# A change to a kernel

A Trainium2 kernel in raw Bass. Each change is traced through the code before it is run; then its result is given, and at the end why.

## The inputs

From the reference program:

~~~python
kernel_name = 'mk_metaformer_d1_conv_nchw512_r2_175e06'
~~~

The reference program's inputs, by name, type and shape:

~~~text
x: float32 [2, 256, 32, 32]
L0_conv_q_w1: float32 [128, 256]
L0_conv_q_g1: float32 [128]
L0_conv_q_b1: float32 [128]
L0_conv_q_w2: float32 [128, 128]
L0_conv_q_g2: float32 [128]
L0_conv_q_b2: float32 [128]
L0_conv_k_w1: float32 [128, 512]
L0_conv_k_g1: float32 [128]
L0_conv_k_b1: float32 [128]
L0_conv_k_w2: float32 [128, 128]
L0_conv_k_g2: float32 [128]
L0_conv_k_b2: float32 [128]
L0_conv_v_w: float32 [128, 512]
L0_conv_v_g: float32 [128]
L0_conv_v_b: float32 [128]
L0_conv_o_w: float32 [256, 128]
L0_conv_o_g: float32 [256]
L0_conv_o_b: float32 [256]
L0_ffn_Wg: float32 [256, 8]
L0_ffn_W1: float32 [8, 256, 1024]
L0_ffn_b1: float32 [8, 1024]
L0_ffn_W2: float32 [8, 1024, 256]
L0_ffn_b2: float32 [8, 256]
~~~

## The kernel

This version passes the check below. Parts that the changes do not touch are left out, as marked.

~~~python
from contextlib import ExitStack
import concourse.bass as bass
from concourse import mybir
F32 = mybir.dt.float32
F32R = mybir.dt.float32r
I32 = mybir.dt.int32
U32 = mybir.dt.uint32
ALU = mybir.AluOpType
ACT = mybir.ActivationFunctionType
AX = mybir.AxisListType
P = 128
B, C, N = 2, 256, 1024
TC = 128
KC = C // P
TOK = B * N
NBLK = TOK // P
UNIT = 512
UNITS = TOK // UNIT
BLKU = UNIT // P
E, H = 8, 1024
HJ = H // P
MBLK = TOK // P
LEAST = 2
BLOCKS = 2 * TOK // P + LEAST * E
TMAX = BLOCKS // 2
WIDE = 3
TILE = WIDE * P
TILES = TMAX + 3
SLOTS = TILES * WIDE
HALF = NBLK // 2
ROW = C + E
RING = 4
WCOLS = KC * H + HJ * C
PIECE = WCOLS // HJ
SCALE = float(TC) ** -0.5
CHAN_EPS, TOK_EPS, GATE_EPS = 1e-6, 1e-5, 1e-6
def metaformer_kernel(nc, x_tok_d, q1_d, q2_d, k1_d, k2_d, v_d, o_d, aff_d, og_d, ob_d,
                      wg_d, w1_d, b1_d, w2_d, b2_d, out_d):
    ctx = ExitStack()
    with ctx:
        def sb(name, shape, dt=F32, stack=ctx):
            return stack.enter_context(nc.sbuf_tensor(name, shape, dt))
        def sem(name):
            return ctx.enter_context(nc.semaphore(name))
        xs_d = nc.dram_tensor("xn_rows", (TOK, ROW), F32, kind="Internal").ap()
# ... lines 46 to 66 left out
        aff = sb("aff", [P, 10])
        w_g = sb("w_g", [P, KC, E])
        b1t = sb("b1t", [P, E * HJ])
        x1 = sb("x1", [P, NBLK, C])
        xn2 = sb("xn2", [P, NBLK, ROW])
        w_raw0 = sb("w_raw0", [P, WCOLS])
        with ExitStack() as s:
            xt2 = sb("xt2", [P, NBLK, KC, P], stack=s)
        w_raw = [w_raw0, sb("w_raw1", [P, WCOLS])]
        with ExitStack() as s:
            x_cn = sb("x_cn", [P, KC, TOK], stack=s)
            expx = [sb(f"expx{i}", [P, N], stack=s) for i in range(2)]
# ... lines 79 to 92 left out
            pt_hi = [sb(f"pt_hi{i}", [P, N // P, UNIT], F32R, s) for i in range(2)]
            pt_lo = [sb(f"pt_lo{i}", [P, N // P, UNIT], F32R, s) for i in range(2)]
        s_w = ctx.enter_context(ExitStack())
        w_hi = [sb(f"w_hi{i}", [P, WCOLS], F32R, s_w) for i in range(2)]
        w_lo = [sb(f"w_lo{i}", [P, WCOLS], F32R, s_w) for i in range(2)]
        with ExitStack() as s:
            qk = [[sb(f"{n}{b}", [P, N], F32R, s) for n in ("q_hi", "q_lo", "k_hi", "k_lo")] for b in range(B)]
            vt = [[sb(f"{n}{b}", [P, N // P, TC], F32R, s) for n in ("vt_hi", "vt_lo")] for b in range(B)]
# ... lines 101 to 106 left out
        h_hi = sb("h_hi", [P, HJ, TILE], F32R, s_t)
        h_lo = sb("h_lo", [P, HJ, TILE], F32R, s_t)
        x_hi = sb("x_hi", [P, KC, TILE], F32R, s_t)
        x_lo = sb("x_lo", [P, KC, TILE], F32R, s_t)
        b2b = sb("b2b", [P, E * C], stack=s_t)
        sb("pad", [P, 4 * TOK + 2 * NBLK * TC + 2 * N - (RING + 2 * HJ + 2 * KC) * TILE - E * C], stack=s_t)
        score_next = sb("score_next", [P, WIDE, E])
        score = sb("score", [P, WIDE, E])
# ... lines 115 to 123 left out
        y_sum = sb("y_sum", [P, WIDE, C], stack=s_y2)
        y_out = sb("y_out", [P, WIDE, C], stack=s_y2)
# ... lines 126 to 164 left out
        before = sb("before", [P, 2, E + 1])
# ... lines 166 to 172 left out
        flags = sb("flags", [1, E])
        bounds = sb("bounds", [1, 2, E], I32)
# ... lines 175 to 189 left out
        banks = ctx.enter_context(nc.psum_tensor("banks", [P, 8, 512], F32))
        x_loaded = [sem(f"x_loaded{u}") for u in range(UNITS)]
        wq_loaded = sem("wq_loaded")
        conv_loaded = sem("conv_loaded")
        bias_loaded = sem("bias_loaded")
        w_loaded = [sem(f"w_loaded{i}") for i in range(2)]
        consts_made = sem("consts_made")
        ones_made = sem("ones_made")
        pool_step = sem("pool_step")
# ... lines 199 to 257 left out
        bounds_ready = sem("bounds_ready")
# ... lines 259 to 261 left out
        x_gathered = sem("x_gathered")
# ... lines 263 to 268 left out
        gelu_done = sem("gelu_done")
# ... lines 270 to 275 left out
        y_added = sem("y_added")
# ... lines 277 to 280 left out
        whi_done = sem("whi_done")
        w_split = sem("w_split")
        block = ctx.enter_context(nc.Block())
        PROJ = ([(kind, b + i) for b in (0, 2) for kind in ("q1", "q2") for i in range(2)]
                + [(kind, b + i) for b in (0, 2) for kind, i in
                   (("k1", 0), ("v", 0), ("k1", 1), ("v", 1), ("k2", 0), ("k2", 1))])
        AT = {item: n for n, item in enumerate(PROJ)}
        GROUPS = NBLK // BLKU
        CTX_BANK = [6, 6, 6, 0]
        O_BANK = [7, 7, 7, 7, 1, 2, 3, 1]
        XT_BANK = [7, 7, 7, 5, 6, 7, 0, 5]
        LG_BANK, RANK_BANK, INV_BANK, TABLE_BANK = (4, 3), (2, 1), 6, 7
        TURN_BANK = [4, 6, 4, 6]
        DVE_NORMS = 2
        POOL_HOTS = 6
        O_STEP = [9, 10, 14, 15]
        def expert_bounds(eng, e):
            word = eng.value_load(bounds[0:1, 0, e:e + 1], min_val=4, max_val=4 * TMAX + 3)
            return word // 4, word % 4 // 2, word % 2
        def load_expert(sp, e):
            raw = w_raw[e % 2]
            sp.dma_start(raw[:, 0:KC * H].rearrange("p (k h) -> p k h", k=KC),
                         w1_d[e].rearrange("(k p) h -> p k h", p=P)).then_inc(w_loaded[e % 2], 16)
            sp.dma_start(raw[:, KC * H:].rearrange("p (j d) -> p j d", j=HJ),
                         w2_d[e].rearrange("(j p) d -> p j d", p=P)).then_inc(w_loaded[e % 2], 16)
        @block.sync
        def _(sp):
            def load_rows(u):
                sp.dma_start(x1[:, u * BLKU:(u + 1) * BLKU, :],
                             x_tok_d[u * UNIT:(u + 1) * UNIT, :].rearrange("(p j) c -> p j c", j=BLKU)
                             ).then_inc(x_loaded[u], 16)
            load_rows(0)
            load_rows(1)
            sp.dma_start(w_q1[:, :, :], q1_d.rearrange("(k p) o -> p k o", p=P)).then_inc(wq_loaded, 16)
            load_rows(2)
            load_rows(3)
            sp.dma_start(w_q2[:, :], q2_d).then_inc(wq_loaded, 16)
            sp.dma_start(aff[:, :], aff_d).then_inc(wq_loaded, 16)
            for dst, src in ((w_k1, k1_d), (w_v, v_d), (w_g, wg_d)):
                sp.dma_start(dst[:, :, :], src.rearrange("(k p) o -> p k o", p=P)).then_inc(conv_loaded, 16)
            for dst, src in ((w_k2, k2_d), (w_o, o_d),
                             (og, og_d.partition_broadcast(P)), (ob, ob_d.partition_broadcast(P))):
                sp.dma_start(dst[:, :], src).then_inc(conv_loaded, 16)
            sp.dma_start(b1t[:, :], b1_d).then_inc(bias_loaded, 16)
            load_expert(sp, 0)
            sp.wait_ge(pv_ready, GROUPS)
            sp.dma_start(b2b[:, :], b2_d.partition_broadcast(P)).then_inc(bias_loaded, 16)
            def store_rows(half):
                sp.wait_ge(xn2_ready, (4, 12)[half])
                sp.wait_ge(xn2_more, 4)
                sp.wait_ge(scores_ready, half + 1)
                sp.dma_start(xs_d[half * HALF * P:(half + 1) * HALF * P, :]
                             .rearrange("(u p j) c -> p u (j c)", p=P, j=BLKU),
                             xn2[:, half * HALF:(half + 1) * HALF, :].rearrange("p (u j) c -> p u (j c)", j=BLKU)
                             ).then_inc(xs_stored, 16)
            store_rows(0)
            sp.wait_ge(x1_ready, NBLK)
            sp.dma_start(out_d[0:TOK, :].rearrange("(u p j) c -> p u (j c)", p=P, j=BLKU),
                         x1[:, :, :].rearrange("p (u j) c -> p u (j c)", j=BLKU)).then_inc(x1_stored, 16)
            store_rows(1)
            sp.wait_ge(lg_ready, NBLK // 2)
            load_expert(sp, 1)
            for e in range(2, E):
                sp.wait_ge(w_split, HJ * (e - 1))
                if e == 2:
                    sp.wait_ge(x_gathered, 16 * WIDE)
                load_expert(sp, e)
        @block.gpsimd
        def _(pool):
            pool.memset(ident[:, :], 0.0).then_inc(pool_step, 1)
            pool.memset(below[:, :], -1.0).then_inc(pool_step, 1)
# ... lines 352 to 378 left out
            def row_norm(u):
                pool.wait_ge(rstd_ready, u + 1)
                for i in range(u * BLKU + DVE_NORMS, (u + 1) * BLKU):
                    pool.tensor_scalar(xn2[:, i, 0:C], x1[:, i, :], mv1[:, i, 0:1], rstd1[:, i:i + 1],
                                       ALU.subtract, ALU.mult).then_inc(normed_more, 1)
# ... lines 384 to 388 left out
            def then(ins):
                steps[0] += 1
                ins.then_inc(newton_step, 1)
                pool.wait_ge(newton_step, steps[0])
# ... lines 393 to 402 left out
            def token_norm(g):
                pool.wait_ge(nmr_ready, g + 1)
                for i in range(g * BLKU + 2, (g + 1) * BLKU):
                    pool.tensor_scalar(xn2[:, i, 0:C], x1[:, i, :], rstd_i[:, i:i + 1].bitcast(F32), nmr[:, i:i + 1],
                                       ALU.mult, ALU.add).then_inc(xn2_more, 1)
            def expert_scores(half):
                pool.wait_ge(norm_ready, half + 1)
                then(pool.tensor_tensor(topg[:, :, :], topp[:, :, :].rearrange("p i k -> p k i"),
                                        g2[:, :].unsqueeze(1).broadcast_to([P, 2, HALF]), ALU.mult))
                then(pool.tensor_tensor(scored[:, :, :, :], hot_e[:, :, :, :],
                                        topg[:, :, :].unsqueeze(3).broadcast_to([P, 2, HALF, E]), ALU.mult))
                pool.tensor_tensor(xn2[:, half * HALF:(half + 1) * HALF, C:], scored[:, 0, :, :], scored[:, 1, :, :],
                                   ALU.add).then_inc(scores_ready, 1)
            def w_low(k):
                c = slice(k * PIECE, (k + 1) * PIECE)
                pool.wait_ge(whi_done, k + 1)
                pool.tensor_tensor(w_lo[0][:, c], w_raw[0][:, c], w_hi[0][:, c].bitcast(F32),
                                   ALU.subtract).then_inc(w_split, 1)
            def row_hots(half):
                pool.wait_ge(rq_ready, half + 1)
                if half:
                    pool.wait_ge(inv_ready, half)
                for i in range(POOL_HOTS):
                    pool.tensor_scalar(hot_r[:, 0, i, :], iota_r[:, :], rf[:, 0, i:i + 1], None, ALU.is_equal
                                       ).then_inc(hot_r_ready, 1)
# ... lines 428 to 441 left out
            def gather(n):
                pool.tensor_copy(idx_in[:, :], row_in[:, bass.ds(n, 1), :].rearrange("p a w -> p (a w)")
                                 ).then_inc(idx_in_set, 1)
                pool.wait_ge(idx_in_set, n + 1)
                pool.sem_inc(gathers_begun, 1)
                for i in range(WIDE):
                    pool.indirect_dma_start(xg[:, i, :], None, xs_d,
                                            bass.IndirectOffsetOnAxis(ap=idx_in[:, i:i + 1], axis=0)
                                            ).then_inc(x_gathered, 16)
            def keep_scores(n):
                pool.wait_ge(x_gathered, (n + 1) * (16 * WIDE))
                pool.sem_inc(scores_begun, 1)
                pool.tensor_copy(score_next[:, :, :], xg[:, :, C:]).then_inc(scores_kept, 1)
            def move_scores(n):
                pool.wait_ge(scores_kept, n + 1)
                pool.sem_inc(scores_begun, 1)
                pool.tensor_copy(score[:, :, :], score_next[:, :, :]).then_inc(scores_moved, 1)
            pool.wait_ge(slots_ready, 1)
            pool.wait_ge(xs_stored, 32)
            gather(0)
            pool.wait_ge(bounds_ready, 2)
            t0, odd0 = 0, 0
            keep_scores(0)
            move_scores(0)
            pool.wait_ge(xg_turned, 1)
            gather(1)
            pool.wait_ge(slots_ready, 2)
            pool.wait_ge(x1_stored, 16)
            def tile(t, e, block, width):
                pool.wait_ge(scores_moved, t + 1)
                keep_scores(t + 1)
                pool.wait_ge(scores_kept, t + 2)
                pool.wait_ge(xg_turned, t + 2)
                gather(t + 2)
                pool.wait_ge(y_added, block * 16 + 16)
                pool.tensor_copy(idx_out[:, :], row_out[:, bass.ds(t, 1), :].rearrange("p a w -> p (a w)")
                                 ).then_inc(idx_out_set, 1)
                pool.wait_ge(idx_out_set, t + 1)
                pool.sem_inc(y_free, 1)
                pool.wait_ge(y_weighted, t + 2)
                pool.sem_inc(adds_begun, 1)
                for i in range(width):
                    pool.indirect_dma_start(out_d, bass.IndirectOffsetOnAxis(ap=idx_out[:, i:i + 1], axis=0),
                                            y_out[:, i, :], None, compute_op=ALU.add).then_inc(y_added, 16)
                move_scores(t + 1)
            for e in range(E):
                t1, odd, more = expert_bounds(pool, e)
                odd1 = pool.value_load(bounds[0:1, 1, e:e + 1], min_val=0, max_val=E)
                with pool.If(odd):
                    tile(t0, e, t0 * 2 + odd0, WIDE)
                with pool.Else():
                    tile(t0, e, t0 * 2 + odd0, 2)
                with pool.If(more):
                    with pool.Fori(t0 + 1, t1) as t:
                        tile(t, e, t * 2 + odd1, 2)
                t0 = t1
                odd0 = odd1
            pool.wait_ge(y_added, t1 * 32 + odd1 * 16 + 16)
            pool.wait_ge(x_gathered, (t1 + 2) * (16 * WIDE))
        @block.scalar
        def _(act):
            act.wait_ge(consts_made, 13)
            act.activation(warm[:, :], eps_c[:, :], ACT.Sqrt)
            def root(u):
                act.wait_ge(var_ready, BLKU * (u + 1))
                act.activation(rstd1[:, u * BLKU:(u + 1) * BLKU], mv1[:, u * BLKU:(u + 1) * BLKU, 1], ACT.Sqrt,
                               bias=eps_c[:, :]).then_inc(std_ready, 1)
            def channels(u):
                act.wait_ge(xn_turned, u + 1)
                act.activation(x_cn[:, :, u * UNIT:(u + 1) * UNIT], banks[:, TURN_BANK[u]:TURN_BANK[u] + 2, :],
                               ACT.Copy).then_inc(xcn_ready, 1)
            def take(kind, u):
                n = AT[kind, u]
# ... lines 515 to 528 left out
            def vt_high(u):
                act.wait_ge(vt_ready, u + 1)
                act.activation(vt[u // 2][0][:, u % 2 * BLKU:(u % 2 + 1) * BLKU, :],
                               banks[:, 5 + u % 2, :].rearrange("p (i c) -> p i c", i=BLKU), ACT.Copy
                               ).then_inc(vt_hi_done, 1)
            def global_exp(b):
                act.wait_ge(gmax_ready, b + 1)
                for k in range(KC):
                    if b:
                        act.wait_ge(gvec_ready, b)
                    act.activation(expx[k][:, :], x_cn[:, k, b * N:(b + 1) * N],
                                   ACT.Exp, bias=gmax[:, b, k:k + 1], accum_out=gsum[:, b, k:k + 1]
                                   ).then_inc(gexp_ready, 1)
# ... lines 542 to 566 left out
            def exp_row(r):
                act.wait_ge(rmax_ready, r + 1)
                if r >= 2:
                    act.wait_ge(t_ready, 2 * (r - 1))
                act.activation(prob[r % 2][:, :].rearrange("p (h m) -> p h m", h=2),
                               banks[:, 2 * (r % 2):2 * (r % 2) + 2, :], ACT.Exp, bias=rneg[:, r:r + 1], scale=SCALE,
                               accum_out=rsum[:, r:r + 1]).then_inc(exp_done, 1)
            def pt_high(r, h):
                g, i = divmod(r, BLKU)
                act.wait_ge(t_ready, 2 * r + h + 1)
                if g >= 2:
                    act.wait_ge(pv_ready, g - 1)
                act.activation(pt_hi[g % 2][:, 4 * h:4 * h + 4, i * P:(i + 1) * P],
                               banks[:, 4 + h, :].rearrange("p (m n) -> p m n", m=4), ACT.Copy
                               ).then_inc(pt_hi_done, 1)
            act.wait_ge(k_split, UNITS)
            def ctx_high(g):
                act.wait_ge(pv_ready, g + 1)
                if g:
                    act.wait_ge(o_ready, 2 * g)
                act.activation(ctx_hi[:, :], banks[:, CTX_BANK[g], :], ACT.Copy).then_inc(ctx_hi_done, 1)
            def token_norm(g):
                act.wait_ge(nmr_ready, g + 1)
                for i in range(g * BLKU, (g + 1) * BLKU if g >= 2 else g * BLKU + 2):
                    act.activation(xn2[:, i, 0:C], x1[:, i, :], ACT.Identity, bias=nmr[:, i:i + 1],
                                   scale=rstd_i[:, i:i + 1].bitcast(F32)).then_inc(xn2_ready, 1)
            def xt_copy(i):
                act.wait_ge(xt_ready, i + 1)
                act.activation(xt2[:, 2 * i:2 * i + 2, :, :],
                               banks[:, XT_BANK[i], :].rearrange("p (i k n) -> p i k n", i=2, k=KC), ACT.Copy
                               ).then_inc(xt_copied, 1)
            def gate_exp(half):
                act.wait_ge(shifted, 2 * half + 2)
                if half:
                    act.wait_ge(norm_ready, half)
                act.activation(gate[:, :, :], low[:, :, :], ACT.Exp).then_inc(expd, 1)
            def w_high(k):
                act.wait_ge(pv_ready, GROUPS)
                act.wait_ge(w_loaded[0], 32)
                c = slice(k * PIECE, (k + 1) * PIECE)
                act.activation(w_hi[0][:, c], w_raw[0][:, c], ACT.Copy).then_inc(whi_done, 1)
            def row_hots(half):
                act.wait_ge(r_neg_ready, half + 1)
                if half:
                    act.wait_ge(inv_ready, half)
                for i in range(HALF):
                    n = half * HALF + i
                    if n >= 2:
                        act.wait_ge(hot_r_more, n - 1)
                    act.activation(apart[:, n % 2, :], iota_r[:, :], ACT.Abs, bias=r_neg[:, i:i + 1]
                                   ).then_inc(r_apart, 1)
                    if i:
                        act.wait_ge(r_apart, n)
                        act.activation(hot_r[:, 1, i - 1, :], apart[:, (n - 1) % 2, :], ACT.Relu, bias=ones[:, 0:1],
                                       scale=-1.0).then_inc(hot_r_more, 1)
                act.wait_ge(r_apart, (half + 1) * HALF)
                act.activation(hot_r[:, 1, HALF - 1, :], apart[:, (HALF - 1) % 2, :], ACT.Relu, bias=ones[:, 0:1],
                               scale=-1.0).then_inc(hot_r_more, 1)
# ... lines 625 to 656 left out
            act.wait_ge(inv_ready, 2)
            act.activation(slot_t[:, :], banks[:, INV_BANK, 0:P], ACT.Copy).then_inc(inv_taken, 1)
            act.activation(warm[:, :], eps_c[:, :], ACT.Gelu)
            def x_high(n):
                act.wait_ge(xg_turned, n + 1)
                act.activation(x_hi[:, :, :], banks[:, 6:8, 0:TILE], ACT.Copy
                               ).then_inc(xhi_done, 1)
            def tile(t, e, width, split):
                w = width * P
                for j in range(HJ):
                    act.wait_ge(l1_ready, t * HJ + (j + 1))
                    act.wait_ge(h_split, t * HJ + (j + 1))
                    bias = b1t[:, e * HJ + j:e * HJ + j + 1]
                    act.activation(h_raw[j % RING][:, 0:w], banks[:, j % RING, 0:w], ACT.Gelu, bias=bias)
                    act.wait_ge(l2_done, t * HJ + (j + 1))
                    act.activation(h_hi[:, j, 0:w], banks[:, j % RING, 0:w], ACT.Gelu, bias=bias
                                   ).then_inc(gelu_done, 1)
                    if split and e + 1 < E:
                        if j == 0:
                            act.wait_ge(w_loaded[(e + 1) % 2], 32 * ((e + 1) // 2 + 1))
                            act.wait_ge(l2_done, t * HJ + HJ)
                        c = slice(j * PIECE, (j + 1) * PIECE)
                        if j == HJ - 1:
                            x_high(t + 1)
                        act.activation(w_hi[(e + 1) % 2][:, c], w_raw[(e + 1) % 2][:, c], ACT.Copy
                                       ).then_inc(whi_done, 1)
                if not (split and e + 1 < E):
                    x_high(t + 1)
            act.sem_inc(gelu_done, RING)
            act.wait_ge(bounds_ready, 2)
            experts = [expert_bounds(act, e) for e in range(E)]
            t0 = 0
            x_high(0)
            act.wait_ge(bias_loaded, 32)
            for e in range(E):
                t1, odd, more = experts[e]
                with act.If(odd):
                    tile(t0, e, WIDE, True)
                with act.Else():
                    tile(t0, e, 2, True)
                with act.If(more):
                    with act.Fori(t0 + 1, t1) as t:
                        tile(t, e, 2, False)
                t0 = t1
        @block.vector
        def _(dve):
            steps = [0]
            def then(ins):
                steps[0] += 1
                ins.then_inc(dve_step, 1)
                dve.wait_ge(dve_step, steps[0])
# ... lines 708 to 716 left out
            def row_stats(u):
                dve.wait_ge(x_loaded[u], 16)
                for i in range(u * BLKU, (u + 1) * BLKU):
                    dve.bn_stats(bst1[:, i, :], x1[:, i, :]).then_inc(dve_step, 1)
                steps[0] += BLKU
                for n, i in enumerate(range(u * BLKU, (u + 1) * BLKU)):
                    dve.wait_ge(dve_step, steps[0] - BLKU + n + 1)
                    dve.bn_aggr(mv1[:, i, :], bst1[:, i, :]).then_inc(var_ready, 1)
# ... lines 725 to 732 left out
            def global_max(b):
                dve.wait_ge(xcn_ready, 2 * b + 2)
                then(dve.tensor_reduce(gmax[:, b, :], x_cn[:, :, b * N:(b + 1) * N], AX.X, ALU.max))
                dve.tensor_scalar(gmax[:, b, :], gmax[:, b, :], -1.0, None, ALU.mult).then_inc(gmax_ready, 1)
# ... lines 737 to 744 left out
            def global_bias(b):
                dve.wait_ge(gproj_ready, b + 1)
                dve.tensor_scalar(kbias[:, b:b + 1], banks[:, 4, 2 * b:2 * b + 1], aff[:, 4:5], aff[:, 5:6],
                                  ALU.mult, ALU.add).then_inc(dve_step, 1)
                dve.tensor_scalar(vbias[:, b:b + 1], banks[:, 4, 2 * b + 1:2 * b + 2], aff[:, 8:9], aff[:, 9:10],
                                  ALU.mult, ALU.add).then_inc(gbias_ready, 1)
                steps[0] += 1
            def split(kind, u, raw, done):
                hi, lo = qk[u // 2][0:2] if kind == "q2" else qk[u // 2][2:4]
                dve.wait_ge(proj_out, AT[kind, u] + 1)
                c = slice(u % 2 * UNIT, (u % 2 + 1) * UNIT)
                then(dve.tensor_copy(hi[:, c], raw[u % 2][:, :]))
                dve.tensor_tensor(lo[:, c], raw[u % 2][:, :], hi[:, c].bitcast(F32), ALU.subtract).then_inc(done, 1)
            def vt_low(u):
                dve.wait_ge(vt_hi_done, u + 1)
                c = slice(u % 2 * BLKU, (u % 2 + 1) * BLKU)
                hi, lo = vt[u // 2]
                dve.tensor_tensor(lo[:, c, :], banks[:, 5 + u % 2, :].rearrange("p (i c) -> p i c", i=BLKU),
                                  hi[:, c, :].bitcast(F32), ALU.subtract).then_inc(vt_split, 1)
            def row_max(r):
                dve.wait_ge(s_ready, r + 1)
                then(dve.tensor_reduce(rmax[:, r:r + 1], banks[:, 2 * (r % 2):2 * (r % 2) + 2, :], AX.XY, ALU.max))
                dve.tensor_scalar(rneg[:, r:r + 1], rmax[:, r:r + 1], -SCALE, None, ALU.mult).then_inc(rmax_ready, 1)
# ... lines 768 to 788 left out
            def pt_low(r, h):
                g, i = divmod(r, BLKU)
                dve.wait_ge(pt_hi_done, 2 * r + h + 1)
                c = pt_hi[g % 2][:, 4 * h:4 * h + 4, i * P:(i + 1) * P]
                dve.tensor_tensor(pt_lo[g % 2][:, 4 * h:4 * h + 4, i * P:(i + 1) * P],
                                  banks[:, 4 + h, :].rearrange("p (m n) -> p m n", m=4), c.bitcast(F32),
                                  ALU.subtract).then_inc(pt_split, 1)
# ... lines 796 to 897 left out
            def column_hot(half, n):
                k, i = divmod(n, HALF)
                b = half * HALF + i
                dve.tensor_scalar(hot_q[:, k, i, :], iota_r[:, :], qf[:, k, i:i + 1], token_id[:, b:b + 1],
                                  ALU.is_equal, ALU.mult).then_inc(hot_q_ready, 1)
# ... lines 903 to 911 left out
            def meanwhile(ins, n):
                steps[0] += 1
                ins.then_inc(dve_step, 1)
                column_hot(1, n)
                dve.wait_ge(dve_step, steps[0])
            dve.wait_ge(y_added, 16)
            def context_low(g):
                dve.wait_ge(ctx_hi_done, g + 1)
                dve.tensor_tensor(ctx_lo[:, :], banks[:, CTX_BANK[g], :], ctx_hi[:, :].bitcast(F32),
                                  ALU.subtract).then_inc(ctx_split, 1)
# ... lines 922 to 969 left out
                              ).then_inc(place_ready, 1)
            then(dve.tensor_scalar(many[:, :], parts[0:1, 0, 1:], 1.0, None, ALU.is_gt))
            then(dve.scalar_tensor_tensor(flags[:, :], parts[0:1, 1, 1:], 2.0, many[:, :], ALU.mult, ALU.add))
            dve.scalar_tensor_tensor(bounds[:, 0, :], before[0:1, 0, 1:], 4.0, flags[:, :], ALU.mult, ALU.add
                                     ).then_inc(bounds_ready, 1)
            dve.tensor_copy(bounds[:, 1, :], before[0:1, 1, 1:]).then_inc(bounds_ready, 1)
            dve.wait_ge(table_ready, 1)
            table = banks[:, TABLE_BANK, 0:SLOTS].rearrange("p (t w) -> p t w", w=WIDE)
            dve.tensor_scalar(row_in[:, :, :], table, -1.0, 0.0, ALU.add, ALU.max).then_inc(slots_ready, 1)
            then(dve.scalar_tensor_tensor(empty[:, :, :], table, 0.0, spare_row[:, :, :], ALU.is_equal, ALU.mult))
            dve.scalar_tensor_tensor(row_out[:, :, :], table, -1.0, empty[:, :, :], ALU.add, ALU.add
                                     ).then_inc(slots_ready, 1)
            dve.wait_ge(bounds_ready, 2)
            experts = [expert_bounds(dve, e) for e in range(E)]
            def x_low(n):
                dve.wait_ge(xhi_done, n + 1)
                dve.tensor_tensor(x_lo[:, :, :], banks[:, 6:8, 0:TILE], x_hi[:, :, :].bitcast(F32),
                                  ALU.subtract).then_inc(x_split, 1)
            def tile(t, e, width, split):
                w = width * P
                for j in range(HJ):
                    dve.wait_ge(gelu_done, t * HJ + (j + 1 + RING))
                    dve.wait_ge(l2_done, t * HJ + (j + 1))
                    dve.tensor_tensor(h_lo[:, j, 0:w], h_raw[j % RING][:, 0:w], h_hi[:, j, 0:w].bitcast(F32),
                                      ALU.subtract).then_inc(h_split, 1)
                    if split and e + 1 < E:
                        c = slice(j * PIECE, (j + 1) * PIECE)
                        if j == HJ - 1:
                            x_low(t + 1)
                        dve.wait_ge(whi_done, HJ * (e + 1) + j + 1)
                        dve.tensor_tensor(w_lo[(e + 1) % 2][:, c], w_raw[(e + 1) % 2][:, c],
                                          w_hi[(e + 1) % 2][:, c].bitcast(F32), ALU.subtract).then_inc(w_split, 1)
                if not (split and e + 1 < E):
                    x_low(t + 1)
                dve.wait_ge(l2_done, t * HJ + 2 * HJ)
                dve.wait_ge(y_weighted, t + 1)
                for i in range(width):
                    ins = dve.tensor_tensor(y_sum[:, i, :], banks[:, 4 + i % 2, i // 2 * C:(i // 2 + 1) * C],
                                            b2b[:, e * C:(e + 1) * C], ALU.add)
                ins.then_inc(y_taken, 1)
                dve.wait_ge(y_free, t + 1)
                dve.wait_ge(scores_moved, t + 1)
                dve.wait_ge(y_taken, t + 2)
                for i in range(width):
                    ins = dve.tensor_scalar(y_out[:, i, :], y_sum[:, i, :], score[:, i, e:e + 1], None, ALU.mult)
                ins.then_inc(y_weighted, 1)
            dve.sem_inc(h_split, RING)
            dve.sem_inc(y_taken, 1)
            dve.sem_inc(y_weighted, 1)
            t0 = 0
            x_low(0)
            dve.wait_ge(bias_loaded, 32)
            for e in range(E):
                t1, odd, more = experts[e]
                with dve.If(odd):
                    tile(t0, e, WIDE, True)
                with dve.Else():
                    tile(t0, e, 2, True)
                with dve.If(more):
                    with dve.Fori(t0 + 1, t1) as t:
                        tile(t, e, 2, False)
                t0 = t1
        @block.tensor
        def _(pe):
            def product3(out, a_hi, a_lo, b_hi, b_lo, start, stop):
                pe.matmul(out, a_hi, b_hi, start=start, stop=False)
                pe.matmul(out, a_hi, b_lo, start=False, stop=False)
                return pe.matmul(out, a_lo, b_hi, start=False, stop=stop)
# ... lines 1038 to 1277 left out
            def turn_x(n):
                pe.wait_ge(x_gathered, (n + 1) * (16 * WIDE))
                for i in range(WIDE):
                    for k in range(KC):
                        ins = pe.transpose(banks[:, 6 + k, i * P:(i + 1) * P], xg[:, i, k * P:(k + 1) * P],
                                           ident[:, :])
                ins.then_inc(xg_turned, 1)
            def layer1(t, e, j, width):
                pe.wait_ge(gelu_done, t * HJ + (j + 1))
                w = width * P
                for k in range(KC):
                    c = slice(k * H + j * P, k * H + (j + 1) * P)
                    ins = product3(banks[:, j % RING, 0:w], w_hi[e % 2][:, c], w_lo[e % 2][:, c], x_hi[:, k, 0:w],
                                   x_lo[:, k, 0:w], k == 0, k == KC - 1)
                ins.then_inc(l1_ready, 1)
            def layer2(t, e, j, width):
                pe.wait_ge(h_split, t * HJ + (j + 1 + RING))
                if j == 0:
                    pe.wait_ge(y_taken, t + 1)
                c = slice(KC * H + j * C, KC * H + (j + 1) * C)
                for i in range(width):
                    r = slice(i * P, (i + 1) * P)
                    out = banks[:, 4 + i % 2, i // 2 * C:(i // 2 + 1) * C]
                    pe.matmul(out, h_hi[:, j, r], w_hi[e % 2][:, c], start=j == 0 and i < 2, stop=False,
                              skip_group_check=width == WIDE)
                    pe.matmul(out, h_hi[:, j, r], w_lo[e % 2][:, c], start=False, stop=False,
                              skip_group_check=width == WIDE)
                    ins = pe.matmul(out, h_lo[:, j, r], w_hi[e % 2][:, c], start=False, stop=j == HJ - 1,
                                    skip_group_check=width == WIDE)
                ins.then_inc(l2_done, 1)
            def tile(t, e, width, new):
                pe.wait_ge(x_split, t + 1)
                if new:
                    pe.wait_ge(w_split, HJ * e + HJ // 2)
                for j in range(RING):
                    layer1(t, e, j, width)
                if new:
                    pe.wait_ge(w_split, HJ * (e + 1))
                for j in range(RING, HJ):
                    layer2(t, e, j - RING, width)
                    layer1(t, e, j, width)
                turn_x(t + 1)
                for j in range(HJ - RING, HJ):
                    layer2(t, e, j, width)
            pe.sem_inc(l2_done, HJ)
            pe.wait_ge(slots_ready, 2)
            for _ in range(10):
                pe.matmul(banks[:, 0, 0:P], ones[:, :], ones[:, :], start=True, stop=True)
            pe.wait_ge(bounds_ready, 2)
            t0 = 0
            turn_x(0)
            for _ in range(8):
                pe.matmul(banks[:, 0, 0:P], ones[:, :], ones[:, :], start=True, stop=True)
            for e in range(E):
                t1, odd, more = expert_bounds(pe, e)
                with pe.If(odd):
                    tile(t0, e, WIDE, True)
                with pe.Else():
                    tile(t0, e, 2, True)
                with pe.If(more):
                    with pe.Fori(t0 + 1, t1) as t:
                        tile(t, e, 2, False)
                t0 = t1
def kernel(**inputs):
    import numpy as np
    import concourse.bacc as bacc
    from concourse.bass_utils import run_bass_kernel_spmd
    a = {k.replace("L0_conv_", "").replace("L0_ffn_", ""): np.asarray(v) for k, v in inputs.items()}
    x = a["x"]
    shape = x.shape
    cn = np.ascontiguousarray(x.reshape(B, C, N))
    tok = np.ascontiguousarray(cn.transpose(0, 2, 1).reshape(TOK, C))
    aff = np.stack([a[n] for n in ("q_g1", "q_b1", "q_g2", "q_b2", "k_g1", "k_b1", "k_g2", "k_b2", "v_g", "v_b")],
                   axis=1)
    arrays = dict(
        x_tok=tok, q1=a["q_w1"].T, q2=a["q_w2"].T, k1=a["k_w1"].T, k2=a["k_w2"].T, v=a["v_w"].T,
        o=a["o_w"].T, aff=aff, og=a["o_g"], ob=a["o_b"], wg=a["Wg"], w1=a["W1"],
        b1=a["b1"].reshape(E, HJ, P).transpose(2, 0, 1).reshape(P, E * HJ), w2=a["W2"],
        b2=a["b2"].reshape(E * C))
    arrays = {f"in_{k}": np.ascontiguousarray(v) for k, v in arrays.items()}
    nc = bacc.Bacc("TRN2", target_bir_lowering=False, num_devices=1)
    args = [nc.dram_tensor(k, v.shape, mybir.dt.from_np(v.dtype), kind="ExternalInput").ap()
            for k, v in arrays.items()]
    out = nc.dram_tensor("out_rows", (TOK + TILE, C), F32, kind="ExternalOutput").ap()
    metaformer_kernel(nc, *args, out)
    rows = run_bass_kernel_spmd(nc, [arrays], core_ids=[0]).results[0]["out_rows"][:TOK]
    return np.ascontiguousarray(rows.reshape(B, N, C).transpose(0, 2, 1)).reshape(shape)
~~~

## The check

Each version is built for the chip and then run in the instruction-level simulator with its race detector on. The run must end, and the outputs must be finite and agree with the reference within bounds. A version can fail by a data race, a semaphore race, a deadlock, NaN or inf, wrong values, a read of memory that it has not written, or a refusal by the build. The simulator fills memory that was never written with NaN and refuses most reads of bytes that still belong to an earlier tile.

## Change 1, to the kernel above

~~~diff
--- before.py
+++ after.py
@@ -67,12 +67,13 @@
         aff = sb("aff", [P, 10])
         w_g = sb("w_g", [P, KC, E])
         b1t = sb("b1t", [P, E * HJ])
+        b1e = sb("b1e", [P, HJ])
         x1 = sb("x1", [P, NBLK, C])
         xn2 = sb("xn2", [P, NBLK, ROW])
-        w_raw0 = sb("w_raw0", [P, WCOLS])
         with ExitStack() as s:
+            sb("w_raw_even", [P, WCOLS], stack=s)
             xt2 = sb("xt2", [P, NBLK, KC, P], stack=s)
-        w_raw = [w_raw0, sb("w_raw1", [P, WCOLS])]
+        w_raw = sb("w_raw", [P, 2, WCOLS])
         with ExitStack() as s:
             x_cn = sb("x_cn", [P, KC, TOK], stack=s)
             expx = [sb(f"expx{i}", [P, N], stack=s) for i in range(2)]
@@ -93,8 +94,8 @@
             pt_hi = [sb(f"pt_hi{i}", [P, N // P, UNIT], F32R, s) for i in range(2)]
             pt_lo = [sb(f"pt_lo{i}", [P, N // P, UNIT], F32R, s) for i in range(2)]
         s_w = ctx.enter_context(ExitStack())
-        w_hi = [sb(f"w_hi{i}", [P, WCOLS], F32R, s_w) for i in range(2)]
-        w_lo = [sb(f"w_lo{i}", [P, WCOLS], F32R, s_w) for i in range(2)]
+        w_hi = sb("w_hi", [P, 2, WCOLS], F32R, s_w)
+        w_lo = sb("w_lo", [P, 2, WCOLS], F32R, s_w)
         with ExitStack() as s:
             qk = [[sb(f"{n}{b}", [P, N], F32R, s) for n in ("q_hi", "q_lo", "k_hi", "k_lo")] for b in range(B)]
             vt = [[sb(f"{n}{b}", [P, N // P, TC], F32R, s) for n in ("vt_hi", "vt_lo")] for b in range(B)]
@@ -192,7 +193,9 @@
         wq_loaded = sem("wq_loaded")
         conv_loaded = sem("conv_loaded")
         bias_loaded = sem("bias_loaded")
-        w_loaded = [sem(f"w_loaded{i}") for i in range(2)]
+        b1_ready = sem("b1_ready")
+        w_loaded = sem("w_loaded")
+        splits_begun = sem("splits_begun")
         consts_made = sem("consts_made")
         ones_made = sem("ones_made")
         pool_step = sem("pool_step")
@@ -295,14 +298,17 @@
         POOL_HOTS = 6
         O_STEP = [9, 10, 14, 15]
         def expert_bounds(eng, e):
-            word = eng.value_load(bounds[0:1, 0, e:e + 1], min_val=4, max_val=4 * TMAX + 3)
-            return word // 4, word % 4 // 2, word % 2
+            word = eng.value_load(bounds[0:1, 0, bass.ds(e, 1)], min_val=4, max_val=132 * TMAX + 3)
+            why = "VectorE counts at most TMAX tiles"
+            first = nc.s_assert_within(word // 128, 0, TMAX - 1, skip_runtime_bounds_check_because=why)
+            after = nc.s_assert_within(word % 128 // 4, 1, TMAX, skip_runtime_bounds_check_because=why)
+            return first, after, word % 4 // 2, word % 2
         def load_expert(sp, e):
-            raw = w_raw[e % 2]
+            raw = w_raw[:, e % 2, :]
             sp.dma_start(raw[:, 0:KC * H].rearrange("p (k h) -> p k h", k=KC),
-                         w1_d[e].rearrange("(k p) h -> p k h", p=P)).then_inc(w_loaded[e % 2], 16)
+                         w1_d[e].rearrange("(k p) h -> p k h", p=P)).then_inc(w_loaded, 16)
             sp.dma_start(raw[:, KC * H:].rearrange("p (j d) -> p j d", j=HJ),
-                         w2_d[e].rearrange("(j p) d -> p j d", p=P)).then_inc(w_loaded[e % 2], 16)
+                         w2_d[e].rearrange("(j p) d -> p j d", p=P)).then_inc(w_loaded, 16)
         @block.sync
         def _(sp):
             def load_rows(u):
@@ -344,7 +350,10 @@
                 sp.wait_ge(w_split, HJ * (e - 1))
                 if e == 2:
                     sp.wait_ge(x_gathered, 16 * WIDE)
+                sp.wait_ge(w_loaded, 32 * e)
                 load_expert(sp, e)
+            sp.wait_ge(w_split, HJ * (E - 1))
+            sp.sem_inc(w_loaded, 32)
         @block.gpsimd
         def _(pool):
             pool.memset(ident[:, :], 0.0).then_inc(pool_step, 1)
@@ -416,7 +425,7 @@
             def w_low(k):
                 c = slice(k * PIECE, (k + 1) * PIECE)
                 pool.wait_ge(whi_done, k + 1)
-                pool.tensor_tensor(w_lo[0][:, c], w_raw[0][:, c], w_hi[0][:, c].bitcast(F32),
+                pool.tensor_tensor(w_lo[:, 0, c], w_raw[:, 0, c], w_hi[:, 0, c].bitcast(F32),
                                    ALU.subtract).then_inc(w_split, 1)
             def row_hots(half):
                 pool.wait_ge(rq_ready, half + 1)
@@ -460,7 +469,6 @@
             pool.wait_ge(xs_stored, 32)
             gather(0)
             pool.wait_ge(bounds_ready, 2)
-            t0, odd0 = 0, 0
             keep_scores(0)
             move_scores(0)
             pool.wait_ge(xg_turned, 1)
@@ -484,9 +492,10 @@
                     pool.indirect_dma_start(out_d, bass.IndirectOffsetOnAxis(ap=idx_out[:, i:i + 1], axis=0),
                                             y_out[:, i, :], None, compute_op=ALU.add).then_inc(y_added, 16)
                 move_scores(t + 1)
-            for e in range(E):
-                t1, odd, more = expert_bounds(pool, e)
-                odd1 = pool.value_load(bounds[0:1, 1, e:e + 1], min_val=0, max_val=E)
+            with pool.Fori(0, E) as e:
+                t0, t1, odd, more = expert_bounds(pool, e)
+                wides = pool.value_load(bounds[0:1, 1, bass.ds(e, 1)], min_val=0, max_val=17 * E)
+                odd0, odd1 = wides // 16, wides % 16
                 with pool.If(odd):
                     tile(t0, e, t0 * 2 + odd0, WIDE)
                 with pool.Else():
@@ -494,10 +503,10 @@
                 with pool.If(more):
                     with pool.Fori(t0 + 1, t1) as t:
                         tile(t, e, t * 2 + odd1, 2)
-                t0 = t1
-                odd0 = odd1
-            pool.wait_ge(y_added, t1 * 32 + odd1 * 16 + 16)
-            pool.wait_ge(x_gathered, (t1 + 2) * (16 * WIDE))
+            last = expert_bounds(pool, E - 1)[1]
+            wide = pool.value_load(bounds[0:1, 1, E - 1:E], min_val=0, max_val=17 * E) % 16
+            pool.wait_ge(y_added, last * 32 + wide * 16 + 16)
+            pool.wait_ge(x_gathered, (last + 2) * (16 * WIDE))
         @block.scalar
         def _(act):
             act.wait_ge(consts_made, 13)
@@ -602,9 +611,9 @@
                 act.activation(gate[:, :, :], low[:, :, :], ACT.Exp).then_inc(expd, 1)
             def w_high(k):
                 act.wait_ge(pv_ready, GROUPS)
-                act.wait_ge(w_loaded[0], 32)
+                act.wait_ge(w_loaded, 32)
                 c = slice(k * PIECE, (k + 1) * PIECE)
-                act.activation(w_hi[0][:, c], w_raw[0][:, c], ACT.Copy).then_inc(whi_done, 1)
+                act.activation(w_hi[:, 0, c], w_raw[:, 0, c], ACT.Copy).then_inc(whi_done, 1)
             def row_hots(half):
                 act.wait_ge(r_neg_ready, half + 1)
                 if half:
@@ -666,30 +675,34 @@
                 for j in range(HJ):
                     act.wait_ge(l1_ready, t * HJ + (j + 1))
                     act.wait_ge(h_split, t * HJ + (j + 1))
-                    bias = b1t[:, e * HJ + j:e * HJ + j + 1]
+                    bias = b1e[:, j:j + 1]
                     act.activation(h_raw[j % RING][:, 0:w], banks[:, j % RING, 0:w], ACT.Gelu, bias=bias)
                     act.wait_ge(l2_done, t * HJ + (j + 1))
                     act.activation(h_hi[:, j, 0:w], banks[:, j % RING, 0:w], ACT.Gelu, bias=bias
                                    ).then_inc(gelu_done, 1)
-                    if split and e + 1 < E:
+                    if split:
                         if j == 0:
-                            act.wait_ge(w_loaded[(e + 1) % 2], 32 * ((e + 1) // 2 + 1))
+                            act.wait_ge(w_loaded, e * 32 + 64)
                             act.wait_ge(l2_done, t * HJ + HJ)
+                            act.sem_inc(splits_begun, 1)
                         c = slice(j * PIECE, (j + 1) * PIECE)
                         if j == HJ - 1:
                             x_high(t + 1)
-                        act.activation(w_hi[(e + 1) % 2][:, c], w_raw[(e + 1) % 2][:, c], ACT.Copy
-                                       ).then_inc(whi_done, 1)
-                if not (split and e + 1 < E):
+                        to = bass.ds((e + 1) % 2, 1)
+                        act.activation(w_hi[:, to, c].rearrange("p a c -> p (a c)"),
+                                       w_raw[:, to, c].rearrange("p a c -> p (a c)"), ACT.Copy).then_inc(whi_done, 1)
+                if not split:
                     x_high(t + 1)
             act.sem_inc(gelu_done, RING)
             act.wait_ge(bounds_ready, 2)
-            experts = [expert_bounds(act, e) for e in range(E)]
-            t0 = 0
             x_high(0)
             act.wait_ge(bias_loaded, 32)
-            for e in range(E):
-                t1, odd, more = experts[e]
+            with nc.Fori(0, E, engines=[act.engine], head_slot={act.engine: 0}) as e:
+                t0, t1, odd, more = expert_bounds(act, e)
+                act.wait_ge(gelu_done, t0 * HJ + RING)
+                act.sem_inc(splits_begun, 1)
+                act.activation(b1e[:, :], b1t[:, bass.ds(e * HJ, HJ)], ACT.Copy).then_inc(b1_ready, 1)
+                act.wait_ge(b1_ready, e + 1)
                 with act.If(odd):
                     tile(t0, e, WIDE, True)
                 with act.Else():
@@ -697,7 +710,6 @@
                 with act.If(more):
                     with act.Fori(t0 + 1, t1) as t:
                         tile(t, e, 2, False)
-                t0 = t1
         @block.vector
         def _(dve):
             steps = [0]
@@ -970,9 +982,11 @@
                               ).then_inc(place_ready, 1)
             then(dve.tensor_scalar(many[:, :], parts[0:1, 0, 1:], 1.0, None, ALU.is_gt))
             then(dve.scalar_tensor_tensor(flags[:, :], parts[0:1, 1, 1:], 2.0, many[:, :], ALU.mult, ALU.add))
-            dve.scalar_tensor_tensor(bounds[:, 0, :], before[0:1, 0, 1:], 4.0, flags[:, :], ALU.mult, ALU.add
+            then(dve.scalar_tensor_tensor(flags[:, :], before[0:1, 0, 1:], 4.0, flags[:, :], ALU.mult, ALU.add))
+            dve.scalar_tensor_tensor(bounds[:, 0, :], before[0:1, 0, 0:E], 128.0, flags[:, :], ALU.mult, ALU.add
                                      ).then_inc(bounds_ready, 1)
-            dve.tensor_copy(bounds[:, 1, :], before[0:1, 1, 1:]).then_inc(bounds_ready, 1)
+            dve.scalar_tensor_tensor(bounds[:, 1, :], before[0:1, 1, 0:E], 16.0, before[0:1, 1, 1:], ALU.mult, ALU.add
+                                     ).then_inc(bounds_ready, 1)
             dve.wait_ge(table_ready, 1)
             table = banks[:, TABLE_BANK, 0:SLOTS].rearrange("p (t w) -> p t w", w=WIDE)
             dve.tensor_scalar(row_in[:, :, :], table, -1.0, 0.0, ALU.add, ALU.max).then_inc(slots_ready, 1)
@@ -980,7 +994,6 @@
             dve.scalar_tensor_tensor(row_out[:, :, :], table, -1.0, empty[:, :, :], ALU.add, ALU.add
                                      ).then_inc(slots_ready, 1)
             dve.wait_ge(bounds_ready, 2)
-            experts = [expert_bounds(dve, e) for e in range(E)]
             def x_low(n):
                 dve.wait_ge(xhi_done, n + 1)
                 dve.tensor_tensor(x_lo[:, :, :], banks[:, 6:8, 0:TILE], x_hi[:, :, :].bitcast(F32),
@@ -992,35 +1005,37 @@
                     dve.wait_ge(l2_done, t * HJ + (j + 1))
                     dve.tensor_tensor(h_lo[:, j, 0:w], h_raw[j % RING][:, 0:w], h_hi[:, j, 0:w].bitcast(F32),
                                       ALU.subtract).then_inc(h_split, 1)
-                    if split and e + 1 < E:
+                    if split:
                         c = slice(j * PIECE, (j + 1) * PIECE)
                         if j == HJ - 1:
                             x_low(t + 1)
-                        dve.wait_ge(whi_done, HJ * (e + 1) + j + 1)
-                        dve.tensor_tensor(w_lo[(e + 1) % 2][:, c], w_raw[(e + 1) % 2][:, c],
-                                          w_hi[(e + 1) % 2][:, c].bitcast(F32), ALU.subtract).then_inc(w_split, 1)
-                if not (split and e + 1 < E):
+                        dve.wait_ge(whi_done, HJ * e + (HJ + j + 1))
+                        to = bass.ds((e + 1) % 2, 1)
+                        dve.tensor_tensor(w_lo[:, to, c].rearrange("p a c -> p (a c)"),
+                                          w_raw[:, to, c].rearrange("p a c -> p (a c)"),
+                                          w_hi[:, to, c].rearrange("p a c -> p (a c)").bitcast(F32),
+                                          ALU.subtract).then_inc(w_split, 1)
+                if not split:
                     x_low(t + 1)
                 dve.wait_ge(l2_done, t * HJ + 2 * HJ)
                 dve.wait_ge(y_weighted, t + 1)
                 for i in range(width):
                     ins = dve.tensor_tensor(y_sum[:, i, :], banks[:, 4 + i % 2, i // 2 * C:(i // 2 + 1) * C],
-                                            b2b[:, e * C:(e + 1) * C], ALU.add)
+                                            b2b[:, bass.ds(e * C, C)], ALU.add)
                 ins.then_inc(y_taken, 1)
                 dve.wait_ge(y_free, t + 1)
                 dve.wait_ge(scores_moved, t + 1)
                 dve.wait_ge(y_taken, t + 2)
                 for i in range(width):
-                    ins = dve.tensor_scalar(y_out[:, i, :], y_sum[:, i, :], score[:, i, e:e + 1], None, ALU.mult)
+                    ins = dve.tensor_scalar(y_out[:, i, :], y_sum[:, i, :], score[:, i, bass.ds(e, 1)], None, ALU.mult)
                 ins.then_inc(y_weighted, 1)
             dve.sem_inc(h_split, RING)
             dve.sem_inc(y_taken, 1)
             dve.sem_inc(y_weighted, 1)
-            t0 = 0
             x_low(0)
             dve.wait_ge(bias_loaded, 32)
-            for e in range(E):
-                t1, odd, more = experts[e]
+            with nc.Fori(0, E, engines=[dve.engine], head_slot={dve.engine: 0}) as e:
+                t0, t1, odd, more = expert_bounds(dve, e)
                 with dve.If(odd):
                     tile(t0, e, WIDE, True)
                 with dve.Else():
@@ -1028,7 +1043,6 @@
                 with dve.If(more):
                     with dve.Fori(t0 + 1, t1) as t:
                         tile(t, e, 2, False)
-                t0 = t1
         @block.tensor
         def _(pe):
             def product3(out, a_hi, a_lo, b_hi, b_lo, start, stop):
@@ -1282,15 +1296,15 @@
                         ins = pe.transpose(banks[:, 6 + k, i * P:(i + 1) * P], xg[:, i, k * P:(k + 1) * P],
                                            ident[:, :])
                 ins.then_inc(xg_turned, 1)
-            def layer1(t, e, j, width):
+            def layer1(t, odd, j, width):
                 pe.wait_ge(gelu_done, t * HJ + (j + 1))
                 w = width * P
                 for k in range(KC):
                     c = slice(k * H + j * P, k * H + (j + 1) * P)
-                    ins = product3(banks[:, j % RING, 0:w], w_hi[e % 2][:, c], w_lo[e % 2][:, c], x_hi[:, k, 0:w],
+                    ins = product3(banks[:, j % RING, 0:w], w_hi[:, odd, c], w_lo[:, odd, c], x_hi[:, k, 0:w],
                                    x_lo[:, k, 0:w], k == 0, k == KC - 1)
                 ins.then_inc(l1_ready, 1)
-            def layer2(t, e, j, width):
+            def layer2(t, odd, j, width):
                 pe.wait_ge(h_split, t * HJ + (j + 1 + RING))
                 if j == 0:
                     pe.wait_ge(y_taken, t + 1)
@@ -1298,46 +1312,46 @@
                 for i in range(width):
                     r = slice(i * P, (i + 1) * P)
                     out = banks[:, 4 + i % 2, i // 2 * C:(i // 2 + 1) * C]
-                    pe.matmul(out, h_hi[:, j, r], w_hi[e % 2][:, c], start=j == 0 and i < 2, stop=False,
+                    pe.matmul(out, h_hi[:, j, r], w_hi[:, odd, c], start=j == 0 and i < 2, stop=False,
                               skip_group_check=width == WIDE)
-                    pe.matmul(out, h_hi[:, j, r], w_lo[e % 2][:, c], start=False, stop=False,
+                    pe.matmul(out, h_hi[:, j, r], w_lo[:, odd, c], start=False, stop=False,
                               skip_group_check=width == WIDE)
-                    ins = pe.matmul(out, h_lo[:, j, r], w_hi[e % 2][:, c], start=False, stop=j == HJ - 1,
+                    ins = pe.matmul(out, h_lo[:, j, r], w_hi[:, odd, c], start=False, stop=j == HJ - 1,
                                     skip_group_check=width == WIDE)
                 ins.then_inc(l2_done, 1)
-            def tile(t, e, width, new):
+            def tile(t, e, odd, width, new):
                 pe.wait_ge(x_split, t + 1)
                 if new:
                     pe.wait_ge(w_split, HJ * e + HJ // 2)
                 for j in range(RING):
-                    layer1(t, e, j, width)
+                    layer1(t, odd, j, width)
                 if new:
-                    pe.wait_ge(w_split, HJ * (e + 1))
+                    pe.wait_ge(w_split, HJ * e + HJ)
                 for j in range(RING, HJ):
-                    layer2(t, e, j - RING, width)
-                    layer1(t, e, j, width)
+                    layer2(t, odd, j - RING, width)
+                    layer1(t, odd, j, width)
                 turn_x(t + 1)
                 for j in range(HJ - RING, HJ):
-                    layer2(t, e, j, width)
+                    layer2(t, odd, j, width)
             pe.sem_inc(l2_done, HJ)
             pe.wait_ge(slots_ready, 2)
             for _ in range(10):
                 pe.matmul(banks[:, 0, 0:P], ones[:, :], ones[:, :], start=True, stop=True)
             pe.wait_ge(bounds_ready, 2)
-            t0 = 0
             turn_x(0)
             for _ in range(8):
                 pe.matmul(banks[:, 0, 0:P], ones[:, :], ones[:, :], start=True, stop=True)
-            for e in range(E):
-                t1, odd, more = expert_bounds(pe, e)
-                with pe.If(odd):
-                    tile(t0, e, WIDE, True)
-                with pe.Else():
-                    tile(t0, e, 2, True)
-                with pe.If(more):
-                    with pe.Fori(t0 + 1, t1) as t:
-                        tile(t, e, 2, False)
-                t0 = t1
+            with pe.Fori(0, E // 2) as pair:
+                for n in range(2):
+                    e = pair * 2 + n
+                    t0, t1, odd, more = expert_bounds(pe, e)
+                    with pe.If(odd):
+                        tile(t0, e, n, WIDE, True)
+                    with pe.Else():
+                        tile(t0, e, n, 2, True)
+                    with pe.If(more):
+                        with pe.Fori(t0 + 1, t1) as t:
+                            tile(t, e, n, 2, False)
 def kernel(**inputs):
     import numpy as np
     import concourse.bacc as bacc
~~~

### Trace

1. Hunks in order.
 - Allocation: `b1e` [P, 8] is added. `w_raw0` becomes the placeholder `w_raw_even` in the stack beside `xt2`. `w_raw`, `w_hi` and `w_lo` become [P, 2, WCOLS].
 - Semaphores: `b1_ready` and `splits_begun` are new. `w_loaded` changes from two semaphores to one.
 - `expert_bounds`: the word now holds first tile, end tile and two flags, read at `bass.ds(e, 1)`.
 - `load_expert` and sync: one semaphore, a new `wait_ge(w_loaded, 32 * e)`, and a trailing `sem_inc(w_loaded, 32)`.
 - Pool: `w_low` indexing, a `Fori` over e, a packed `wides` word, and final waits from reloaded words.
 - Scalar: `w_high` waits on the shared semaphore, bias comes through `b1e`, split runs for every e, and a `Fori` replaces the unrolled loop.
 - Vector: packed `bounds`, dynamic slices, split for every e, `Fori`.
 - Tensor: `odd` picks the weight half, with a `Fori` over pairs.

2. Space and layout. WCOLS = 2·1024 + 8·256 = 4096 columns, 16 KiB. `w_raw_even` plus `xt2` (16·2·128·4 = 16 KiB) span 32 KiB, and `w_raw` takes those same bytes once the stack closes. So `w_raw[:, 0]` lies on the placeholder and `w_raw[:, 1]` on `xt2`, exactly the old places. Growth is 32 bytes for `b1e`; no total can be formed from the printed lines.

3. Does the packed bounds word decode? TMAX = (2·2048/128 + 16)/2 = 24. The largest word is 24·128 + 24·4 + 3 = 3171, exact in fp32. `// 128`, `% 128 // 4`, `% 4 // 2` and `% 2` recover the parts, since 4·24+3 = 99 < 128. The second `flags` write sits in `then`, so `bounds` reads it completed. `wides` is at most 8·17 = 136 and its low part at most 8 < 16. Column 0 of `before` is newly read here; its writer lies in left-out lines and nothing printed contradicts it.

4. Is `b1e` overwritten while a Gelu still reads it? Before the copy stands `act.wait_ge(gelu_done, t0 * HJ + RING)`. `gelu_done` starts at RING by `sem_inc` and gains 8 per tile, so that value means every Gelu of tiles below t0 has finished. The first write follows `bias_loaded` ≥ 32, so `b1t` is there. `wait_ge(b1_ready, e + 1)` puts the copy before its readers. Closed.

5. Weight halves. At e, tile t0 splits expert e+1 into half (e+1)%2. Half 1 at e = 2 was last read by expert 1's layers; `wait_ge(l2_done, t * HJ + HJ)` with the initial 8 means all layer2 of earlier tiles is done. The vector engine follows `whi_done` ≥ 8e+8+j+1. PE at e waits `w_split` ≥ 8e+4, then 8e+8: for e = 0 the pool's 8, for e = 7 all 64 through expert 7. With `pair*2+n`, `odd` = n matches e%2. The same halves as before are reached.

6. What does the extra split at e = 7 do? It reads half 0 of `w_raw` (expert 6) and writes half 0 of `w_hi`/`w_lo`, while PE uses half 1. Its wait is `w_loaded` ≥ 7·32+64 = 288. Eight loads give 256, so SP's `sem_inc(w_loaded, 32)` supplies the missing 32. No deadlock: SP waits `w_split` ≥ 56, reached in expert 5's first tile.

7. Which increments can meet each `w_loaded` wait on the scalar engine? The wait at e is 32e+64, intended to mean loads 0 to e+1 are complete.
 - e = 0: 64, loads 0 and 1. Load 2 is issued only after SP's own `w_loaded` ≥ 64, so nothing later can contribute.
 - e = 3: 160, loads 0 to 4. Load 5 is issued after SP sees 160. Sound.
 - e = 5: 224, loads 0 to 6. Load 7 is issued after SP sees 224. Sound.
 - e = 6: 256, intended to mean load 7 has landed.

8. Can the trailing increment stand in for load 7? SP's last trip, e = 7, runs `wait_ge(w_split, 48)`, `wait_ge(w_loaded, 224)` and `load_expert(sp, 7)`. Next are `sp.wait_ge(w_split, HJ * (E - 1))` = 56 and `sp.sem_inc(w_loaded, 32)`. No `w_loaded` ≥ 256 stands between them.
 `w_split` = 56 is seven experts of 8 pieces, experts 0 to 6. Expert 6 is split during expert 5's first tile, and that split waited only for 224. So 56 says nothing about load 7's two DMAs, still possibly in flight.
 The increment then lifts 224 to 256 and meets the scalar wait at e = 6 without load 7. `w_raw[:, 1, c]` could be copied with expert 5's bytes or with half-landed ones.

9. Does anything else order load 7 before that? Being on SP's queue is not enough: the Trainium skill's DMA page says only the full completion increment shows that the data has landed, and warns of the count being filled by a different transfer. The increment is an SP instruction that does not wait for the DMA. Between e = 5's split and e = 6's wait, the scalar engine waits on no other fact about load 7. Pool, vector and PE wait on nothing that load 7 raises. The value 256 is therefore reachable by different sets of increments on one semaphore.

10. Timing. Load 7 is issued near expert 4's first split and moves 2 MiB, while expert 4's tile and part of expert 5's tile still run. In a typical run it lands first and the values come out right. The lack of order remains on every schedule, and a race detector looks for that.

11. A similar place at the start: `w_high` waits `w_loaded` ≥ 32 while load 1 is issued after `lg_ready` ≥ 8 with no wait for load 0. Previously the two loads used separate semaphores. Whether `w_high` is tied before `lg_ready` sits in left-out lines; it is a second suspicion only.

12. Remaining places. `b2b[:, bass.ds(e * C, C)]` and `score[:, i, bass.ds(e, 1)]` stay in bounds for e = 0 to 7. The pool's final waits use expert 7's end tile and low nibble, the same sums as before. `splits_begun` has no printed waiter.

13. Weighing. Layout, halves, bounds and the bias copy all close. The single `w_loaded` with its early `sem_inc` does not: the wait for 256 at e = 6 can be met by load 7 or by SP's increment. A stale read of `w_raw` is possible behind it, but the unordered increment is certain in the structure, so a semaphore race is the failure forecast first.

Verdict before the run: it fails with a semaphore race (chance of passing: 14 in 100).

### Result

The version failed with a semaphore race.

~~~text
SemaphoreRace: Activation (I-1194) waits for semaphore $108 w_loaded >= 256, which can be met by SP (I-107) (incremented it to 240), SP (I-108) (incremented it to 256) and also by SP (I-110) (incremented it to 288): on hardware the wait may pass after either.
~~~

## Trying a fix

Step 8 found it: SP (I-107) and SP (I-108) are load 7's increments to 240 and 256, SP (I-110) the trailing `sem_inc` to 288. It must wait for all eight loads. Step 11's load 1 likewise lacks a wait for load 0.

~~~diff
--- before.py
+++ after.py
@@ -346,4 +346,5 @@
             store_rows(1)
             sp.wait_ge(lg_ready, NBLK // 2)
+            sp.wait_ge(w_loaded, 32)
             load_expert(sp, 1)
             for e in range(2, E):
@@ -354,4 +355,5 @@
                 load_expert(sp, e)
             sp.wait_ge(w_split, HJ * (E - 1))
+            sp.wait_ge(w_loaded, 32 * E)
             sp.sem_inc(w_loaded, 32)
         @block.gpsimd
~~~

Now 32 requires load 0, and 256 requires all eight loads; each later increment is ordered after those counted. Neither SP wait can deadlock, because both await DMAs already issued. The scalar wait for 288 at e = 7 is still supplied. Space is unchanged. The remaining risk is a second fault in expert 7's extra split or in the pool's closing waits, which the first report may have hidden. Chance of passing: 85 in 100.

The patched version passed the check.

The run bears out the cause in the simulator; the patched version was not run on a chip. The wait for `32 * E` cures the fault and keeps the change's merged semaphore and loops, at the cost of holding SP's last increment. The wait for 32 gives up any overlap of loads 0 and 1. Whether it is needed rests on left-out lines. No other printed place needs it. The try's "It must wait for all eight loads" is too strict: an increment held until `w_split` reaches `HJ * E`, which comes after the scalar wait for 256, would be ordered as well.

## Why change 1 failed

For a wait for at least a count, an uncounted increment is safe if ordered after the wait or after the increments counted; SP's `sem_inc` was ordered after neither. Earlier each parity had its own semaphore, no plain increment reached either, and the split that released a load had itself waited for that parity's previous load.

A run on a chip could go wrong: ScalarE could copy stale `w_raw[:, 1, :]`. With load 7 issued well ahead, wrong values are likely rare; not run.

The trace in hindsight. The trace's forecast of a semaphore race was right, and step 8 decided it. Step 10 is loose in "Load 7 is issued near expert 4's first split": `w_split` ≥ 48 means the split of expert 5, made in expert 4's first tile, is complete, and load 6 must also have landed. Step 11's doubt, load 1 against `w_high`'s wait for 32, rests on left-out lines; the failing run's report does not name it, and the patched version, which orders load 1 anyway, cannot settle it. Step 2's "exactly the old places" leaves out that `b1e`, allocated before both halves, moves them by the 32 bytes that the step counts; what shares their bytes is the same. Step 3's column 0 of `before` also rested on left-out lines, and the pass supports it in the simulator.

To carry over. When an increment is added to a semaphore, by a merge or by a plain `sem_inc`, check it against every wait for a lower count: it is safe if ordered after that wait or after all the increments that the wait counts.
